# A change to a kernel

A Trainium2 kernel in raw Bass. Each change is traced through the code before it is run; then its result is given, and at the end why.

## The inputs

From the reference program:

~~~python
kernel_name = 'mk_flamingo_gated_d1_seqx_r8_8b3bd0'
~~~

The reference program's inputs, by name, type and shape:

~~~text
x: float32 [2, 256, 256]
ctx_512: float32 [2, 512, 64]
g_xattn: float32 [1]
g_ffn: float32 [1]
L0_xattn_Wq: float32 [256, 256]
L0_xattn_Wkv_expand: float32 [512, 64]
L0_xattn_Wout: float32 [256, 256]
L0_ffn_router_weight: float32 [64, 256]
L0_ffn_gate_up_proj: float32 [64, 256, 192]
L0_ffn_down_proj: float32 [64, 96, 256]
~~~

## The kernel

This version passes the check below. Parts that the changes do not touch are left out, as marked.

~~~python
from contextlib import ExitStack
import concourse.bass as bass
from concourse import mybir
ALU = mybir.AluOpType
ACT = mybir.ActivationFunctionType
AX = mybir.AxisListType
F32 = mybir.dt.float32
BF16 = mybir.dt.bfloat16
F16 = mybir.dt.float16
F32R = mybir.dt.float32r
U32 = mybir.dt.uint32
P = 128
B, S, H = 2, 256, 256
NH, HD, L = 16, 16, 64
E, I, TOPK, CAP = 64, 96, 8, 128
TILES = B * S // P
QT = S // P
# ... lines 18 to 20 left out
QUADS = B * NH // 4
# ... lines 22 to 24 left out
WORK = 4352
XW = H + E
Y_RING = 4
XE_RING = 5
XE_SEMS = 8
# ... lines 30 to 32 left out
NO_TOKEN = TILES * P
NO_ROW = EARLY * CAP
CHUNK = 4
ROUTES = ((0, 1), (2,), (3,))
ROWS = GATHERED * TOPK
RANKS = TILES * TOPK
SINGLES = 9
FIRST_FOUND = 5
FAR = 1024
MAGIC = float(3 << 22)
NOT_CHOSEN = -1e30
# ... lines 44 to 48 left out
def flamingo_moe(nc, x, ctx_kv, g_xattn, g_ffn, wq, wkv, wout, router, gate_up, down, out):
    with ExitStack() as stack:
        def sb(name, shape, dt=F32):
            return stack.enter_context(nc.sbuf_tensor(name, shape, dt))
        def sem(name):
            return stack.enter_context(nc.semaphore(name))
        scores = stack.enter_context(nc.psum_tensor("scores", [P, 4, 512], F32))
        bank = [scores[:, j, :] for j in range(4)]
        bank += [stack.enter_context(nc.psum_tensor(f"bank{i}", [P, 512], F32)) for i in range(4, 8)]
        xn2_dram = nc.dram_tensor("xn2_dram", (TILES * P + 1, XW), F32, kind="Internal").ap()
        ye_dram = nc.dram_tensor("ye_dram", (EARLY * CAP + 1, H), F32, kind="Internal").ap()
        gate_w = sb("gate_w", [P, E, KC * 2 * I])
        down_all = sb("down_all", [P, E, H])
        x_sb = sb("x_sb", [P, TILES, H])
        xn = sb("xn", [P, TILES, H])
# ... lines 64 to 74 left out
        gates = sb("gates", [P, 2])
        parity = sb("parity", [P, 2])
        minus_one = sb("minus_one", [P, 2])
# ... lines 78 to 83 stand in the diff
        logvar = sb("logvar", [P, TILES])
        rstd = sb("rstd", [P, TILES])
        negtop = sb("negtop", [P, TILES])
        rmean = sb("rmean", [P, 1])
        sum8 = sb("sum8", [P, TILES])
        exp8 = sb("exp8", [P, TILES, TOPK])
        share = sb("share", [P, TILES])
        place1 = sb("place1", [P, TILES, E])
        slot_token = sb("slot_token", [P, E], U32)
        row8 = sb("row8", [P, ROWS], U32)
        rT = sb("rT", [P, KC, E])
        expert_far = sb("expert_far", [P, E])
        xe = sb("xe", [P, XE_RING, XW])
        scatter = [sb(f"scatter{b}", [P, TILES * P], F32R) for b in range(2)]
        y_high = [sb(f"y_high{b}", [P, H], F32R) for b in range(2)]
        y_low = [sb(f"y_low{b}", [P, H], F32R) for b in range(2)]
        work = sb("work", [P, WORK])
        def carver(tensor, words):
            used = [0]
            def take(n, dt=F32, parts=P):
                a = tensor[0:parts, used[0]:used[0] + n]
                used[0] += n
                assert used[0] <= words
                return a if dt == F32 else a.bitcast(dt)
            return take
        down_w, zero_row = down_all[0:I], down_all[I:I + 1].rearrange("p e h -> p (e h)")[:, 0:XW]
        reserved = gate_w[:, RESERVED:E, :].rearrange("p e n -> p (e n)")
        reserved_words = (E - RESERVED) * KC * 2 * I
        take = carver(reserved, reserved_words)
# ... lines 113 to 122 left out
        take = carver(reserved, reserved_words)
        take(reserved_words - RANK_CHUNKS * CHUNK * KC * 2 * I)
        rank_expert = take(RANKS * E // 2, F16).rearrange("p (r e) -> p r e", e=E)
        rank_place = [take(TOPK * CAP // 2, F16).rearrange("p (k s) -> p k s", s=CAP) for _ in range(TILES)]
        take = carver(xe[:].rearrange("p r n -> p (r n)"), XE_RING * XW)
        wq_sb = take(KC * H).rearrange("p (o i) -> p o i", o=KC)
        wout_sb = take(KC * H).rearrange("p (o i) -> p o i", o=KC)
        tops = take(2 * QT * P).rearrange("p (y t c) -> p y t c", y=2, t=QT)
        take = carver(work, WORK)
        woT = take(GROUPS * H).rearrange("p (g n) -> p g n", g=GROUPS)
        attT = take(GROUPS * S).rearrange("p (g t) -> p g t", g=GROUPS)
        rden = take(S)
        x1T = take(QT * KC * P).rearrange("p (t k n) -> p t k n", t=QT, k=KC)
        router_sb = take(H, parts=E)
        shifted = [take(S) for _ in range(2)]
        take = carver(work, WORK)
        onehot = [take(TILES * P // 2, F16).rearrange("p (t s) -> p t s", t=TILES) for _ in range(2)]
        y_sb = [take(H) for _ in range(Y_RING)]
# ... lines 141 to 145 left out
        rp = take(TILES * E).rearrange("p (t e) -> p t e", t=TILES)
        rp2 = take(TILES * E).rearrange("p (t e) -> p t e", t=TILES)
        far = take(TILES * E).rearrange("p (t e) -> p t e", t=TILES)
        rselb = take(TILES * E // 2, BF16).rearrange("p (t e) -> p t e", t=TILES)
        top = take(RANKS).rearrange("p (t k) -> p t k", t=TILES)
        far8 = take(RANKS)
# ... lines 152 to 157 stand in the diff
        def xe_of(e):
            if e < XE_RING:
                return xe[:, e, :], 0
            if e < XE_SEMS:
                at = (e - XE_RING) * XW
                return xn[:].rearrange("p t h -> p (t h)")[:, at:at + XW], 0
            at = (e - XE_SEMS) * XW
            return used_gates[:, at:at + XW], used_up(at + XW)
        def weight_of(e):
            return xe_of(e)[0][:, H + e:H + e + 1]
        def row_of(c):
            at = (E - XE_SEMS) * XW + c * H
            return used_gates[:, at:at + H], used_up(at + H)
        def y_bank(e):
            return bank[0 if e % 2 else 2]
        x_in = [sem(f"x_in{b}") for b in range(B)]
        wq_in, ctx_in, wkv_in, wout_in, router_in, gates_in = (
            sem(n) for n in ("wq_in", "ctx_in", "wkv_in", "wout_in", "router_in", "gates_in"))
        gate_w_in, down_w_in = sem("gate_w_in"), sem("down_w_in")
        gate_w_late_in = [sem(f"gate_w_late_in{c}") for c in range((E - RESERVED) // CHUNK)]
        ident_built, eps_built, consts, warm_built = sem("ident_built"), sem("eps_built"), sem("consts"), sem("warm_built")
        parity_built, v_zeroed, k_act, k_dve = sem("parity_built"), sem("v_zeroed"), sem("k_act"), sem("k_dve")
        wkv_turned, ctx_turned, wq_turned, router_turned, wout_turned, xn_turned = (
            sem(n) for n in ("wkv_turned", "ctx_turned", "wq_turned", "router_turned", "wout_turned", "xn_turned"))
        wqT_done, wkvT_done, ctxT_done, woT_done, rT_done = (
            sem(n) for n in ("wqT_done", "wkvT_done", "ctxT_done", "woT_done", "rT_done"))
        xn_done, xnT_act, xnT_dve = sem("xn_done"), sem("xnT_act"), sem("xnT_dve")
        var_done, log_done, rstd_done = sem("var_done"), sem("log_done"), sem("rstd_done")
        k_mm, v_mm, v_done = sem("k_mm"), sem("v_mm"), sem("v_done")
        q_mm, q_act, q_dve = sem("q_mm"), sem("q_act"), sem("q_dve")
        scored, topped, tops_turned, shifted_done = (sem(n) for n in ("scored", "topped", "tops_turned", "shifted_done"))
        scored_again, exped, causal, pv_done = (sem(n) for n in ("scored_again", "exped", "causal", "pv_done"))
        router_centred = sem("router_centred")
        den_logged, rden_done = sem("den_logged"), sem("rden_done")
# ... lines 192 to 197 stand in the diff
        onehot_done, slots_mm, slots_done, rows_ready = (
            sem(n) for n in ("onehot_done", "slots_mm", "slots_done", "rows_ready"))
        places_known, distances, ranked_act, ranked_done, ranked_mm, all_slots = (
            sem(n) for n in ("places_known", "distances", "ranked_act", "ranked_done", "ranked_mm", "all_slots"))
        xe_in = [sem(f"xe_in{i}") for i in range(XE_SEMS)]
        xe_turned, xeT_done, gu_mm, silu_done, hid_done, hid_turned, hT_done, y_mm, y_done = (
            sem(n) for n in ("xe_turned", "xeT_done", "gu_mm", "silu_done", "hid_done", "hid_turned",
                             "hT_done", "y_mm", "y_done"))
        y_out = [sem(f"y_out{i}") for i in range(Y_RING)]
        y_high_done, y_low_done, scatter_done, scattered = (
            sem(n) for n in ("y_high_done", "y_low_done", "scatter_done", "scattered"))
        zero_built, zero_stored = sem("zero_built"), sem("zero_stored")
        row_in = [sem(f"row_in{c}") for c in range(ROWS)]
        shared_done, out_act, out_dve, stored = sem("shared_done"), sem("out_act"), sem("out_dve"), sem("stored")
        dve_step = sem("dve_step")
# ... lines 213 to 217 left out
        def turned_tops_in(i):
            return bank[4 if i == 0 else 7 if i < QUADS - 1 else 0]
# ... lines 220 to 225 left out
            return (bank[7], bank[7], bank[2])[n]
        def turned_in(n):
            return (bank[7], bank[3], bank[4])[n]
# ... lines 229 to 235 stand in the diff
            return spread_in(e) + 2
        def halves(b):
            return b[:].rearrange("p (g t) -> p g t", g=GROUPS)
        block = stack.enter_context(nc.Block())
        @block.sync
        def _(sp):
            def load_x(b):
                sp.dma_start(x_sb[:, QT * b:QT * b + QT, :], x_tiles[:, QT * b:QT * b + QT, :]).then_inc(x_in[b], 16)
            load_x(0)
            sp.dma_start(wq_sb, wq.rearrange("(o p) i -> p o i", p=P)).then_inc(wq_in, 16)
            load_x(1)
            sp.dma_start(wout_sb, wout.rearrange("(o p) i -> p o i", p=P)).then_inc(wout_in, 16)
            sp.dma_start(router_sb, router).then_inc(router_in, 16)
            sp.wait_ge(x_in[0], 16)
            sp.wait_ge(wkv_in, 16)
            sp.wait_ge(ctx_in, 32)
            sp.wait_ge(wq_in, 16)
            sp.wait_ge(x_in[1], 16)
            def load_gate(e, n, signal):
                sp.dma_start(gate_w[:, e:e + n, :].rearrange("p e (c f) -> p e c f", c=KC),
                             gate_up[e:e + n].rearrange("e (c p) f -> p e c f", c=KC)).then_inc(signal, 16)
            for e in range(0, E, CHUNK):
                if e < RESERVED:
                    load_gate(e, CHUNK, gate_w_in)
                sp.dma_start(down_w[:, e:e + CHUNK, :],
                             down[e:e + CHUNK].rearrange("e i h -> i e h")).then_inc(down_w_in, 16)
            sp.wait_ge(zero_built, 1)
# ... lines 263 to 275 stand in the diff
            for e in range(EARLY):
                sp.wait_ge(y_done, e + 1)
                sp.dma_start(ye_dram[e * CAP:e * CAP + CAP, :], y_sb[e % Y_RING]).then_inc(y_out[e % Y_RING], 16)
                late = RESERVED + e - LATE_FROM
                if RESERVED <= late < E:
                    if late == E - RANK_CHUNKS * CHUNK:
                        sp.wait_ge(all_slots, 1)
                    load_gate(late, 1, gate_w_late_in[(late - RESERVED) // CHUNK])
            sp.wait_ge(out_act, 1)
            sp.dma_start(out_tiles[:, 0, :], xn[:, 0, :]).then_inc(stored, 16)
            sp.wait_ge(out_dve, 1)
            sp.dma_start(out_tiles[:, SHARED, :], xn[:, SHARED, :]).then_inc(stored, 16)
            sp.wait_ge(stored, 16 * TILES)
        @block.gpsimd
        def _(pool):
# ... lines 291 to 315 left out
            def count_up(out, pattern, base, per_partition):
                const(pool.iota(out, pattern=pattern, base=base, channel_multiplier=per_partition,
                                allow_small_or_imprecise_dtypes=True))
# ... lines 319 to 324 stand in the diff
            pool.wait_ge(consts, n_consts[0])
            pool.memset(zero_row, 0.0).then_inc(zero_built, 1)
            pool.wait_ge(zero_built, 1)
# ... lines 328 to 334 stand in the diff
            for i in range(QUADS):
                causal_probs(i)
            last_token, last_row = pool.to_reg(NO_TOKEN), pool.to_reg(NO_ROW)
            for t in ROUTES[0]:
# ... lines 339 to 344 stand in the diff
                rows, free_after = xe_of(e)
                if e < SINGLES:
                    pool.wait_ge(slots_done, e + 1)
# ... lines 348 to 351 left out
                if e >= SINGLES:
                    pool.wait_ge(gu_mm, max(free_after, e - LEAD - (e - SINGLES) // GAIN))
                pool.indirect_dma_start(
                    out=rows, out_offset=None, in_=xn2_dram,
                    in_offset=bass.IndirectOffsetOnAxis(ap=slot_token[:, e:e + 1], axis=0),
                    bounds_check=last_token, oob_is_err=False).then_inc(xe_in[e % XE_SEMS], 16)
# ... lines 358 to 360 left out
            for c in range(ROWS):
                rows, free_after = row_of(c)
                pool.wait_ge(gu_mm, max(free_after, min(E, ROWS_FROM + 2 * c // 3)))
                pool.indirect_dma_start(
                    out=rows, out_offset=None, in_=ye_dram,
                    in_offset=bass.IndirectOffsetOnAxis(ap=row8[:, c:c + 1], axis=0),
                    bounds_check=last_row, oob_is_err=False).then_inc(row_in[c], 16)
        @block.tensor
        def _(pe):
# ... lines 370 to 374 left out
            def stay_warm(b, times):
                for _ in range(times):
                    nc.tensor.matmul(b[:], warm[:], warm[:].unsqueeze(1).broadcast_to([P, 4, P]), start=True, stop=True)
# ... lines 378 to 392 left out
            def score(i):
# ... lines 394 to 399 left out
                for qt, cols in enumerate((slice(0, P), slice(P, 3 * P))):
                    for j in range(4):
                        rows, at = slice(HP * j, HP * j + HP), b * S
# ... lines 403 to 407 left out
            def turn_tops(i):
                pe.wait_ge(topped, 2 * i + 2)
                turn_blocks([(tops[:, i % 2, t, :], turned_tops_in(i)[:, t * P:t * P + P]) for t in range(QT)], tops_turned)
            def score_again(i, p):
                b, g, y = quad_of(i)
                pe.wait_ge(shifted_done, i + 1)
                if i or p:
                    pe.wait_ge(exped, 4 * i + 2 * p)
                for kt, cols in enumerate((slice(0, 2 * P), slice(2 * P, 3 * P))):
                    for j in (2 * p, 2 * p + 1):
                        rows, at = slice(HP * j, HP * j + HP), b * S
                        last = nc.tensor.matmul(bank[4 + j % 2][:, cols], kT[rows, y, g, at + kt * P:at + kt * P + P],
                                                shifted[i % 2][rows, kt * P:S], start=(kt == 0), stop=True,
                                                skip_group_check=True)
                        if kt:
# ... lines 423 to 432 stand in the diff
                        last = nc.tensor.matmul(bank[6][HP * j:HP * j + HP, den * S + kt * P:den * S + S], weights,
                                                probT[i % 2][:, j, kt * 2 * P:2 * P + kt * P],
                                                start=(y == 0 and kt == 0 and den == 0),
                                                stop=(y == 1 and kt == 1), skip_group_check=True)
                if kt:
                    last.then_inc(pv_done, 1)
            def project(n):
                pe.wait_ge(attT_done, GROUPS * (1 if n == 0 else B))
                for c, t in enumerate(ROUTES[n]):
                    for g in range(GROUPS):
                        last = nc.tensor.matmul(projected_in(n)[:, c * H:c * H + H], attT[:, g, t % QT * P:t % QT * P + P],
                                                woT[:, g, :], start=(g == 0), stop=(g == GROUPS - 1))
                last.then_inc(projected, 1)
            def turn_x1(n):
                pe.wait_ge(x1_done, n + 1)
                turn_blocks([(x_sb[:, t, k * P:k * P + P], turned_in(n)[:, (c * KC + k) * P:(c * KC + k + 1) * P])
                             for c, t in enumerate(ROUTES[n]) for k in range(KC)], x1_turned)
            def logits(n):
                pe.wait_ge(x1T_done, n + 1)
                for t in ROUTES[n]:
                    for k in range(KC):
                        last = nc.tensor.matmul(logits_of(t), x1T[:, t % QT, k, :], rT[:, k, :],
                                                start=(k == 0), stop=(k == KC - 1))
                last.then_inc(logits_done, 1)
            def count(n):
                pe.wait_ge(selected, n + 1)
                for c, t in enumerate(ROUTES[n]):
                    for q in range(t + 1):
                        last = nc.tensor.matmul(counts_of(n)[:, c, :], earlier[:] if q == t else ones[:],
                                                rselb[:, q, :], start=(q == 0), stop=(q == t))
                last.then_inc(counted, 1)
# ... lines 464 to 477 left out
            pe.wait_ge(xn_done, QT)
# ... lines 479 to 494 left out
            for i in range(QUADS):
# ... lines 496 to 523 left out
                if i == 0:
# ... lines 525 to 531 left out
                    stay_warm(bank[6], 4)
                elif i == 1:
                    for g in range(GROUPS):
                        queries(g, 1, bank[7][:, g * S:g * S + S])
                elif i == 2:
                    values_in(1, bank[7])
                elif i == 3:
# ... lines 539 to 541 left out
                elif i == 4:
# ... lines 543 to 545 left out
                elif i == 5:
                    project(0)
                elif i == 6:
                    turn_x1(0)
                elif i == 7:
                    stay_warm(bank[3], 3)
                    count(0)
                if i:
                    attend(i - 1, 0)
                score_again(i, 1)
                if i:
# ... lines 557 to 579 stand in the diff
                pe.wait_ge(onehot_done, e + 1)
                if e:
                    pe.wait_ge(slots_done, e)
                for t in range(TILES):
                    last = nc.tensor.matmul(bank[0][:, 0:1], onehot[e % 2][:, t, :], ids16[:, t:t + 1],
                                            start=(t == 0), stop=(t == TILES - 1))
                last.then_inc(slots_mm, 1)
            def find_ranked(t):
                if t == 0:
                    pe.wait_ge(ranked_act, 1)
                else:
                    pe.wait_ge(ranked_done, t)
# ... lines 592 to 598 stand in the diff
                if e:
                    pe.wait_ge(xeT_done, e)
                rows = xe_of(e)[0][:, 0:H].rearrange("s (c p) -> s c p", c=KC)
# ... lines 602 to 614 left out
            def scatter_of(e):
# ... lines 616 to 618 left out
                for t in range(SHARED if e < EARLY else TILES):
                    first = t >= SHARED and e == EARLY
                    for part in (0, 1):
                        last = nc.tensor.matmul(bank[6 + t // 2][:, t % 2 * H:t % 2 * H + H],
                                                scatter[e % 2][:, t * P:t * P + P], (y_high, y_low)[part][e % 2][:],
                                                start=(first and t % 2 == 0 and part == 0),
                                                stop=(e == E - 1 and part == 1), skip_group_check=True)
                    if e == E - 1 and t == SHARED - 1:
                        last.then_inc(shared_done, 1)
                last.then_inc(scattered, 1)
            def down_of(e):
                pe.wait_ge(hT_done, e + 1)
                if e >= 2:
                    pe.wait_ge(y_done, e - 1)
                elif e == 1:
                    pe.wait_ge(slots_done, SINGLES)
                nc.tensor.matmul(y_bank(e)[:, 0:H], hT[e % 2], down_w[:, e, :], start=True, stop=True).then_inc(y_mm, 1)
            def turn_hidden(e):
                pe.wait_ge(hid_done, e + 1)
# ... lines 638 to 647 stand in the diff
                if 0 <= s < E:
# ... lines 649 to 658 stand in the diff
                            pe.wait_ge(all_slots, 1)
                        scatter_of(e)
                if 0 <= s - 2 < E:
# ... lines 662 to 667 stand in the diff
        def _(act):
            copy = nc.scalar.copy
            act.dma_start(wkv_sb, wkv.rearrange("(p r) l -> p r l", r=4)).then_inc(wkv_in, 16)
            for b in range(B):
                act.dma_start(ctx_sb[:, QT * b:QT * b + QT, :],
                              ctx_kv[b, 0:S, :].rearrange("(p t) l -> p t l", t=QT)).then_inc(ctx_in, 16)
            nc.scalar.preload_act_table_set("natural_log_exp_and_others")
            def spread(n, tiles):
                act.wait_ge(eps_built, 1)
                act.wait_ge(var_done, n + 1)
                nc.scalar.activation(logvar[:, tiles], mv[:, tiles, 1], ACT.Ln, bias=eps[:]).then_inc(log_done, 1)
                act.wait_ge(log_done, n + 1)
                nc.scalar.activation(rstd[:, tiles], logvar[:, tiles], ACT.Exp, scale=-0.5).then_inc(rstd_done, 1)
            def keys(y, b):
                nc.scalar.activation(kT[:, y, :, b * S:b * S + S], halves(bank[5 + b]), ACT.Identity,
                                     bias=minus_one[:, y:y + 1], scale=parity[:, y:y + 1]).then_inc(k_act, 1)
            def keep_values(b, a):
                v_in = a[:].rearrange("p (t h d) -> p t h d", t=QT, d=HD)
                for y in range(2):
                    copy(v_sb[:, QT * b:QT * b + QT, y::2, y * HD:y * HD + HD], v_in[:, :, y::2, :]).then_inc(v_done, 1)
            def queries(y, b, into, a):
                nc.scalar.activation(into, a, ACT.Copy, scale=parity[:, y:y + 1]).then_inc(q_act, 1)
# ... lines 690 to 693 left out
            spread(0, slice(0, QT))
            act.wait_ge(wq_turned, 1)
            nc.scalar.activation(wqT.rearrange("p k n -> p (k n)"), bank[4][:], ACT.Copy,
                                 scale=float(HD) ** -0.5).then_inc(wqT_done, 1)
# ... lines 698 to 712 left out
            def exps(i, p):
                if i >= 2 and p == 0:
                    act.wait_ge(pv_done, i - 1)
                for j in (2 * p, 2 * p + 1):
                    act.wait_ge(scored_again, 4 * i + j + 1)
                    nc.scalar.activation(probT[i % 2][:, j, :], bank[4 + j % 2][:, 0:3 * P], ACT.Exp).then_inc(exped, 1)
            def invert_sums(pair):
                act.wait_ge(pv_done, 2 * pair + 2)
                if pair:
                    act.wait_ge(attT_done, pair)
                nc.scalar.activation(rden, bank[6][:, S:2 * S], ACT.Ln).then_inc(den_logged, 1)
                act.wait_ge(den_logged, pair + 1)
                nc.scalar.activation(rden, rden, ACT.Exp, scale=-1.0).then_inc(rden_done, 1)
            def keep_x1T(n):
                act.wait_ge(x1_turned, n + 1)
                tiles = slice(0, QT) if n == 0 else slice(n - 1, n)
                wide = len(ROUTES[n]) * KC * P
                copy(x1T[:, tiles].rearrange("p t k n -> p (t k n)"), turned_in(n)[:, 0:wide]).then_inc(x1T_done, 1)
            def exp_logits(n):
# ... lines 732 to 738 stand in the diff
            for i in range(QUADS):
                if i >= 3 and i % 2:
                    invert_sums(i // 2 - 1)
                if i == 6:
                    spread(2, slice(0, QT))
# ... lines 744 to 747 left out
                elif i == 1:
# ... lines 749 to 751 left out
                elif i == 2:
                    act.wait_ge(v_mm, 2)
                    keep_values(1, bank[7])
                elif i == 3:
# ... lines 756 to 758 left out
                    nc.scalar.activation(tgates[:], gates[:], ACT.Exp, scale=2.0).then_inc(gates_exped, 1)
                elif i == 4:
                    act.wait_ge(router_turned, 1)
                    copy(rT[:].rearrange("p k n -> p (k n)"), bank[7][:, 0:KC * E]).then_inc(rT_done, 1)
                elif i == 6:
                    keep_x1T(0)
# ... lines 765 to 784 stand in the diff
                    act.wait_ge(xe_turned, e + 1)
                    if e >= 2:
                        act.wait_ge(gu_mm, e - 1)
                    copy(xeT[e % 2].rearrange("p k t -> p (k t)"), bank[1][:, 0:KC * P]).then_inc(xeT_done, 1)
                if 0 <= s < E:
# ... lines 790 to 793 left out
                    nc.scalar.activation(sil[e % 2], bank[3 + e % 2][:, 0:I], ACT.Silu).then_inc(silu_done, 1)
                if 0 <= s - 2 < E:
# ... lines 796 to 800 left out
                    nc.scalar.activation(y_sb[e % Y_RING], y_bank(e)[:, 0:H], ACT.Copy,
                                         scale=weight_of(e)).then_inc(y_done, 1)
# ... lines 803 to 809 left out
            for t in range(SHARED):
                copy(xn[:, t, :], bank[6][:, t * H:t * H + H]).then_inc(out_act, 1)
            act.wait_ge(out_act, 2)
            act.dma_start(out_tiles[:, 1, :], xn[:, 1, :]).then_inc(stored, 16)
            act.wait_ge(out_dve, 2)
            act.dma_start(out_tiles[:, SHARED + 1, :], xn[:, SHARED + 1, :]).then_inc(stored, 16)
        @block.vector
        def _(dve):
            v = nc.vector
            steps = [0]
            def then(ins):
                steps[0] += 1
                ins.then_inc(dve_step, 1)
                dve.wait_ge(dve_step, steps[0])
# ... lines 824 to 837 left out
            def moments(tiles):
                for t in tiles:
                    last = v.bn_stats(stats[:, t, :], x_sb[:, t, :])
                then(last)
                for t in tiles:
                    last = v.bn_aggr(mv[:, t, :], stats[:, t, :])
                last.then_inc(var_done, 1)
            def normalise(n, tiles, signal):
                dve.wait_ge(rstd_done, n + 1)
                for t in tiles:
                    v.tensor_scalar(xn[:, t, :], x_sb[:, t, :], mv[:, t, 0:1], rstd[:, t:t + 1],
                                    ALU.subtract, ALU.mult).then_inc(signal, 1)
# ... lines 850 to 864 left out
            def normalise_values(pair):
# ... lines 866 to 868 left out
                v.tensor_tensor(attT[:, pair % GROUPS, :], bank[6][:, 0:S], rden, ALU.mult).then_inc(attT_done, 1)
# ... lines 870 to 877 left out
            def queries(g, a):
                v.tensor_scalar(qT[:, 0, g, 0:S], a, parity[:, 0:1], None, ALU.mult).then_inc(q_dve, 1)
            def keys(y, b):
                v.tensor_scalar(kT[:, y, :, b * S:b * S + S], halves(bank[5 + b]), parity[:, y:y + 1],
                                minus_one[:, y:y + 1], ALU.mult, ALU.add).then_inc(k_dve, 1)
# ... lines 883 to 886 left out
            normalise(1, range(QT, TILES), xn_done)
# ... lines 888 to 890 left out
            def open_gates():
                dve.wait_ge(gates_exped, 1)
                then(v.tensor_scalar(tgates[:], tgates[:], 1.0, None, ALU.add))
                then(v.reciprocal(tgates[:], tgates[:]))
                v.tensor_scalar(tgates[:], tgates[:], -2.0, 1.0, ALU.mult, ALU.add).then_inc(tanh_done, 1)
            def centre_router():
                dve.wait_ge(router_in, 16)
                then(v.tensor_reduce(rmean[0:E], router_sb, AX.X, ALU.add))
                then(v.tensor_scalar(rmean[0:E], rmean[0:E], 1.0 / H, None, ALU.mult))
                v.tensor_scalar(router_sb, router_sb, rmean[0:E], None, ALU.subtract).then_inc(router_centred, 1)
            def residual(n):
                dve.wait_ge(tanh_done, 1)
                dve.wait_ge(projected, n + 1)
                for c, t in enumerate(ROUTES[n]):
# ... lines 905 to 913 stand in the diff
                for t in ROUTES[n]:
                    last = v.max(top[:, t, :], logits_of(t))
                then(last)
# ... lines 917 to 932 stand in the diff
                tiles = tiles_of(n)
                dve.wait_ge(selected, n + 1)
                then(v.tensor_tensor(far[:, tiles, :], rselb[:, tiles, :],
                                     expert_far[:].unsqueeze(1).broadcast_to([P, len(ROUTES[n]), E]), ALU.mult))
            def place(n):
                tiles = tiles_of(n)
                dve.wait_ge(counted, n + 1)
                v.scalar_tensor_tensor(out=place1[:, tiles, :], in0=counts_of(n), scalar=1.0, in1=rselb[:, tiles, :],
                                       op0=ALU.add, op1=ALU.mult).then_inc(placed, 1)
            def rank_experts(b):
                tiles, ranks = slice(QT * b, QT * b + QT), slice(QT * b * TOPK, QT * (b + 1) * TOPK)
                dve.wait_ge(placed, 1 if b == 0 else len(ROUTES))
                then(v.tensor_tensor(far[:, tiles, :], far[:, tiles, :], place1[:, tiles, :], ALU.subtract))
                for t in range(QT * b, QT * b + QT):
                    last = v.max(far8[:, t * TOPK:t * TOPK + TOPK], far[:, t, :])
                then(last)
                then(v.tensor_scalar(up8[:, ranks], far8[:, ranks], 1.0 / FAR, 0.2495, ALU.mult, ALU.add))
                then(v.tensor_scalar(up8[:, ranks], up8[:, ranks], MAGIC, -MAGIC, ALU.add, ALU.add))
                v.scalar_tensor_tensor(out=place8[:, ranks], in0=up8[:, ranks], scalar=float(FAR),
                                       in1=far8[:, ranks], op0=ALU.mult, op1=ALU.subtract).then_inc(places_known, 1)
                dve.wait_ge(places_known, b + 1)
            def mark_experts(b, part):
                t = QT * b + part
                ranks = slice(t * TOPK, t * TOPK + TOPK)
                then(v.tensor_tensor(rank_expert[:, ranks, :], expert_up[:].unsqueeze(1).broadcast_to([P, TOPK, E]),
                                     up8[:, ranks].unsqueeze(2).broadcast_to([P, TOPK, E]), ALU.is_equal))
                then(v.tensor_scalar(rank_expert[:, ranks, :], rank_expert[:, ranks, :], ids[:, t:t + 1], None, ALU.mult))
# ... lines 960 to 963 left out
            def read_ranked():
                dve.wait_ge(ranked_mm, TILES)
                v.tensor_scalar(slot_token[:, SINGLES:E], bank[7][:, TILES * E + SINGLES:TILES * E + E],
                                float(NO_TOKEN), None, ALU.add).then_inc(all_slots, 1)
            def find_rows():
                up, place_in = up8[:, SHARED * TOPK:RANKS], place8[:, SHARED * TOPK:RANKS]
                past, row = past8[:, 0:ROWS], far8[:, SHARED * TOPK:RANKS]
                v.tensor_scalar(past, place_in, float(CAP), float(NO_ROW), ALU.is_gt, ALU.mult)
                then(v.scalar_tensor_tensor(out=row, in0=up, scalar=-float(CAP), in1=place_in, op0=ALU.mult, op1=ALU.add))
                then(v.scalar_tensor_tensor(out=row, in0=row, scalar=float(E * CAP - 1), in1=past,
                                            op0=ALU.add, op1=ALU.max))
                v.tensor_scalar(row8[:], row, float(NO_ROW), None, ALU.min).then_inc(rows_ready, 1)
            def add_row(c):
                t = SHARED + c // TOPK
                dve.wait_ge(row_in[c], 16)
                then(v.tensor_tensor(x_sb[:, t, :], x_sb[:, t, :], row_of(c)[0], ALU.add))
            for i in range(QUADS):
# ... lines 981 to 984 left out
                if i == 6:
                    normalise(2, ROUTES[0], xn2_done)
                if i >= 3 and i % 2:
                    normalise_values(i // 2 - 1)
                if i + 1 < QUADS:
                    find_tops(i + 1)
                if i == 2:
                    centre_router()
                if i == 4:
# ... lines 994 to 1022 stand in the diff
                for t in range(TILES):
                    last = v.tensor_scalar(onehot[e % 2][:, t, :], slot1[:], place1[:, t, e:e + 1], None, ALU.is_equal)
                last.then_inc(onehot_done, 1)
            def read_slots(e):
                dve.wait_ge(slots_mm, e + 1)
                v.tensor_scalar(slot_token[:, e:e + 1], bank[0][:, 0:1], float(NO_TOKEN), None,
                                ALU.add).then_inc(slots_done, 1)
            dve.wait_ge(placed, len(ROUTES))
            def hide(e):
                dve.wait_ge(silu_done, e + 1)
                if e >= 2:
                    dve.wait_ge(hid_turned, e - 1)
                v.tensor_tensor(hid[e % 2], sil[e % 2], bank[3 + e % 2][:, I:2 * I], ALU.mult).then_inc(hid_done, 1)
            for e in range(FIRST_FOUND):
# ... lines 1037 to 1065 stand in the diff
                elif s == 20:
                    find_rows()
                for e in range(E):
# ... lines 1069 to 1075 left out
                    dve.wait_ge(y_done, e + 1)
                    v.tensor_copy(y_high[e % 2][:], y_sb[e % Y_RING]).then_inc(y_high_done, 1)
                    dve.wait_ge(y_high_done, e + 1)
                    v.tensor_tensor(y_low[e % 2][:], y_sb[e % Y_RING], y_high[e % 2][:].bitcast(F32),
                                    ALU.subtract).then_inc(y_low_done, 1)
# ... lines 1081 to 1084 left out
            for t in range(SHARED, TILES):
                v.tensor_tensor(xn[:, t, :], bank[6 + t // 2][:, t % 2 * H:t % 2 * H + H], x_sb[:, t, :],
# ... lines 1087 to 1089 left out
_OUTS = [((B, S, H), 'float32')]
# ... lines 1091 to 1108 left out
~~~

## The check

Each version is built for the chip and then run in the instruction-level simulator with its race detector on. The run must end, and the outputs must be finite and agree with the reference within bounds. A version can fail by a data race, a semaphore race, a deadlock, NaN or inf, wrong values, a read of memory that it has not written, or a refusal by the build. The simulator fills memory that was never written with NaN and refuses most reads of bytes that still belong to an earlier tile.

## Change 1, to the kernel above

~~~diff
--- before.py
+++ after.py
@@ -78,6 +78,7 @@
         warm = sb("warm", [P, P], BF16)
         tgates = sb("tgates", [P, 2])
         eps = sb("eps", [P, 1])
+        no_token = sb("no_token", [P, 1], U32)
         one = sb("one", [P, 1])
         stats = sb("stats", [P, TILES, 6])
         mv = sb("mv", [P, TILES, 2])
@@ -152,6 +153,9 @@
         up8 = take(RANKS)
         place8 = take(RANKS)
         past8 = take(RANKS)
+        take = carver(work, WORK)
+        take(2048)
+        unread = take(XW)
         used_gates = gate_w[:].rearrange("p e n -> p (e n)")
         def used_up(word):
             return (word - 1) // (KC * 2 * I) + 1
@@ -192,6 +196,8 @@
         attT_done, projected, x1_done = (sem(n) for n in ("attT_done", "projected", "x1_done"))
         gates_exped, tanh_done = sem("gates_exped"), sem("tanh_done")
         xn2_done, xn2_stored, xn2_first_stored = sem("xn2_done"), sem("xn2_stored"), sem("xn2_first_stored")
+        unread_in, xn2_pool, weighted_pool = sem("unread_in"), sem("xn2_pool"), sem("weighted_pool")
+        summed, share_done = sem("summed"), sem("share_done")
         x1_turned, x1T_done, logits_done = sem("x1_turned"), sem("x1T_done"), sem("logits_done")
         top_done, logits_exped, selected, counted, placed, weighted = (
             sem(n) for n in ("top_done", "logits_exped", "selected", "counted", "placed", "weighted"))
@@ -229,7 +235,7 @@
         def tiles_of(n):
             return slice(ROUTES[n][0], ROUTES[n][-1] + 1)
         def found_in(s):
-            return {0: (5,), 1: (6,), 2: (7, 8)}.get(s, ())
+            return (FIRST_FOUND + s - 1,) if 1 <= s <= SINGLES - FIRST_FOUND else ()
         def spread_in(e):
             return e + (4 if e < 8 else 3 if e < 16 else 2)
         def scattered_in(e):
@@ -263,13 +269,16 @@
             sp.dma_start(xn2_dram[NO_TOKEN:NO_TOKEN + 1, :], zero_row).then_inc(zero_stored, 16)
             sp.dma_start(ye_dram[NO_ROW:NO_ROW + 1, :], zero_row[:, 0:H]).then_inc(zero_stored, 16)
             def store_weights(n):
-                sp.wait_ge(weighted, n + 1)
+                if n == 0:
+                    sp.wait_ge(weighted, 1)
+                else:
+                    sp.wait_ge(weighted_pool, n)
                 tiles = tiles_of(n)
                 sp.dma_start(xn2_dram[tiles.start * P:tiles.stop * P, H:XW].rearrange("(t p) e -> p t e", p=P),
                              rp[:, tiles, :]).then_inc(xn2_stored, 16)
             store_weights(0)
             for t in range(QT, TILES):
-                sp.wait_ge(xn2_done, t + 1)
+                sp.wait_ge(xn2_pool, t - QT + 1)
                 sp.dma_start(xn2_dram[t * P:t * P + P, 0:H], xn[:, t, :]).then_inc(xn2_stored, 16)
             store_weights(1)
             store_weights(2)
@@ -319,6 +328,7 @@
             count_up(slot1[:], [[1, P]], 1, 0)
             count_up(ids[:], [[P, TILES]], -NO_TOKEN, 1)
             count_up(ids16[:], [[P, TILES]], -NO_TOKEN, 1)
+            count_up(no_token[:], [[0, 1]], NO_TOKEN, 0)
             count_up(tokens[:], [[1, TILES * P]], 0, 0)
             count_up(expert_up[:], [[-1, E]], E, 0)
             count_up(expert_far[:], [[-FAR, E]], E * FAR, 0)
@@ -328,7 +338,7 @@
             def causal_probs(i):
                 for p in range(2):
                     pool.wait_ge(exped, 4 * i + 2 * p + 2)
-                    for c in (0, 2):
+                    for c in (2, 0) if p == 0 else (0, 2):
                         part = probT[i % 2][:, 2 * p:2 * p + 2, c * P:c * P + P]
                         pool.affine_select(out=part, in_=part, compare_op=ALU.is_ge, fill=0.0, base=0,
                                            pattern=[[0, 2], [1, P]], channel_multiplier=-1).then_inc(causal, 1)
@@ -339,6 +349,20 @@
                 pool.wait_ge(xn2_done, t + 1)
                 pool.dma_start(xn2_dram[t * P:t * P + P, 0:H], xn[:, t, :]).then_inc(xn2_first_stored, 16)
             pool.wait_ge(zero_stored, 32)
+            pool.indirect_dma_start(
+                out=unread, out_offset=None, in_=xn2_dram,
+                in_offset=bass.IndirectOffsetOnAxis(ap=no_token[:], axis=0),
+                bounds_check=last_token, oob_is_err=False).then_inc(unread_in, 16)
+            pool.wait_ge(rstd_done, 4)
+            for t in range(QT, TILES):
+                pool.tensor_scalar(xn[:, t, :], x_sb[:, t, :], mv[:, t, 0:1], rstd[:, t:t + 1],
+                                   ALU.subtract, ALU.mult).then_inc(xn2_pool, 1)
+            pool.wait_ge(share_done, 1)
+            for t in range(QT, TILES):
+                pool.wait_ge(logits_exped, t + 1)
+                pool.tensor_scalar(rp[:, t, :], rp[:, t, :], share[:, t:t + 1], tgates[:, 1:2],
+                                   ALU.mult, ALU.mult).then_inc(weighted_pool, 1)
+            pool.wait_ge(unread_in, 16)
             pool.wait_ge(xn2_first_stored, 16 * QT)
             pool.wait_ge(xn2_stored, 16 * (QT + len(ROUTES)))
             for e in range(E):
@@ -423,10 +447,9 @@
                             last.then_inc(scored_again, 1)
             def attend(i, kt):
                 b, g, y = quad_of(i)
-                if kt == 0:
-                    pe.wait_ge(causal, 4 * i + 4)
-                    if y == 0 and i:
-                        pe.wait_ge(attT_done, i // 2)
+                pe.wait_ge(causal, 4 * i + 3 + kt)
+                if kt == 0 and y == 0 and i:
+                    pe.wait_ge(attT_done, i // 2)
                 for den in (0, 1):
                     for j in range(4):
                         weights = ones_of[:, y, :] if den else v_sb[:, QT * b + kt, 8 * g + 2 * j + y, :]
@@ -557,23 +580,24 @@
                     attend(i - 1, 1)
                 if i == 6:
                     logits(0)
-            stay_warm(bank[3], 8)
+            stay_warm(bank[3], 4)
             attend(QUADS - 1, 0)
             attend(QUADS - 1, 1)
             stay_warm(bank[3], 6)
             project(1)
             project(2)
-            pe.wait_ge(exped, 4 * QUADS)
-            stay_warm(bank[5], 6)
             turn_x1(1)
+            stay_warm(bank[1], 2)
+            turn_x1(2)
             logits(1)
-            turn_x1(2)
+            stay_warm(bank[1], 2)
             logits(2)
-            for n in (1, 2):
-                count(n)
+            stay_warm(bank[1], 3)
+            count(1)
             for t in range(SHARED):
                 nc.tensor.matmul(bank[6][:, t * H:t * H + H], ident[:], x_sb[:, t, :], start=(t == 0), stop=False,
                                  skip_group_check=True)
+            count(2)
             pe.wait_ge(gate_w_in, 16 * (RESERVED // CHUNK))
             pe.wait_ge(down_w_in, 16 * (E // CHUNK))
             def find_slots(e):
@@ -592,7 +616,7 @@
                 for k in range(TOPK):
                     r = t * TOPK + k
                     last = nc.tensor.matmul(bank[7][:, TILES * E:TILES * E + E], rank_place[t][:, k, :],
-                                            rank_expert[:, r, :], start=(r == 0), stop=(r == RANKS - 1))
+                                            rank_expert[:, r, :], start=(t == 1 and k == 0), stop=(r == RANKS - 1))
                 last.then_inc(ranked_mm, 1)
             def turn_rows(e):
                 pe.wait_ge(xe_in[e % XE_SEMS], 16 * (e // XE_SEMS) + 16)
@@ -638,10 +662,13 @@
                 if e:
                     pe.wait_ge(hT_done, e)
                 nc.tensor.transpose(bank[5][0:I, 0:P], hid[e % 2], ident[:]).then_inc(hid_turned, 1)
-            stay_warm(bank[0], 5)
+            find_ranked(1)
+            stay_warm(bank[1], 2)
             for e in range(FIRST_FOUND):
                 find_slots(e)
-                stay_warm(bank[4], 2)
+                if e + 1 < FIRST_FOUND:
+                    stay_warm(bank[4], 2)
+            find_ranked(0)
             for s in range(-1, E + 4):
                 if s + 1 < E and s:
                     turn_rows(s + 1)
@@ -649,10 +676,6 @@
                     gate_up_of(s)
                 if s == 0:
                     turn_rows(s + 1)
-                for e in found_in(s):
-                    find_slots(e)
-                if s in (1, 3, 4, 5):
-                    find_ranked((1, 3, 4, 5).index(s))
                 for e in range(E):
                     if scattered_in(e) == s and s < E:
                         if e == EARLY:
@@ -662,6 +685,10 @@
                     down_of(s - 2)
                 if 0 <= s - 1 < E:
                     turn_hidden(s - 1)
+                for e in found_in(s):
+                    find_slots(e)
+                if s in (4, 5):
+                    find_ranked(s - 2)
                 if s >= E:
                     scatter_of(s - 4)
         @block.scalar
@@ -732,7 +759,7 @@
                 act.wait_ge(top_done, n + 1)
                 for t in ROUTES[n]:
                     nc.scalar.activation(exp8[:, t, :], top[:, t, :], ACT.Exp, bias=negtop[:, t:t + 1],
-                                         scale=rstd[:, t:t + 1], accum_out=sum8[:, t:t + 1])
+                                         scale=rstd[:, t:t + 1], accum_out=sum8[:, t:t + 1]).then_inc(summed, 1)
                 for t in ROUTES[n]:
                     nc.scalar.activation(rp[:, t, :], logits_of(t), ACT.Exp, bias=negtop[:, t:t + 1],
                                          scale=rstd[:, t:t + 1]).then_inc(logits_exped, 1)
@@ -765,20 +792,20 @@
                 elif i == 7:
                     exp_logits(0)
                 exps(i, 1)
+            invert_sums(QUADS // 2 - 1)
+            for n in (1, 2):
+                keep_x1T(n)
+            spread(3, slice(QT, TILES))
+            for n in (1, 2):
+                exp_logits(n)
+            nc.scalar.preload_act_table(ACT.Silu)
             act.wait_ge(places_known, 1)
             act.wait_ge(consts, n_consts[0])
             for k in range(TOPK):
                 nc.scalar.activation(rank_place[0][:, k, :], slot1[:], ACT.Abs, bias=place8[:, k:k + 1],
                                      scale=-1.0).then_inc(distances, 1)
-            invert_sums(QUADS // 2 - 1)
             act.wait_ge(distances, TOPK)
             nc.scalar.activation(rank_place[0], rank_place[0], ACT.Relu, bias=one[:], scale=-1.0).then_inc(ranked_act, 1)
-            for n in (1, 2):
-                keep_x1T(n)
-                spread(2 + n, tiles_of(n))
-            for n in (1, 2):
-                exp_logits(n)
-            nc.scalar.preload_act_table(ACT.Silu)
             for s in range(-1, E + 3):
                 if s + 1 < E:
                     e = s + 1
@@ -905,9 +932,9 @@
                     last = v.scalar_tensor_tensor(out=x_sb[:, t, :], in0=projected_in(n)[:, c * H:c * H + H],
                                                   scalar=tgates[:, 0:1], in1=x_sb[:, t, :], op0=ALU.mult, op1=ALU.add)
                 last.then_inc(x1_done, 1)
-            def spread_of(n):
+            def spread_of(n, tiles):
                 dve.wait_ge(x1_done, n + 1)
-                moments(ROUTES[n])
+                moments(tiles)
             def choose(n):
                 dve.wait_ge(logits_done, n + 1)
                 tiles = tiles_of(n)
@@ -917,16 +944,15 @@
                 for t in ROUTES[n]:
                     last = v.match_replace(rp2[:, t, :], top[:, t, :], logits_of(t), NOT_CHOSEN)
                 then(last)
-                v.tensor_scalar(rselb[:, tiles, :], rp2[:, tiles, :], NOT_CHOSEN, None, ALU.is_le).then_inc(selected, 1)
-                dve.wait_ge(rstd_done, n + 3)
+                dve.wait_ge(rstd_done, min(n, 1) + 3)
                 for t in ROUTES[n]:
                     last = v.tensor_scalar(negtop[:, t:t + 1], top[:, t, 0:1], rstd[:, t:t + 1], -1.0, ALU.mult, ALU.mult)
                 last.then_inc(top_done, 1)
-            def weigh(n):
-                tiles = tiles_of(n)
-                dve.wait_ge(logits_exped, tiles.stop)
-                then(v.reciprocal(share[:, tiles], sum8[:, tiles]))
-                for t in ROUTES[n]:
+                v.tensor_scalar(rselb[:, tiles, :], rp2[:, tiles, :], NOT_CHOSEN, None, ALU.is_le).then_inc(selected, 1)
+            def weigh():
+                dve.wait_ge(logits_exped, QT)
+                then(v.reciprocal(share[:, 0:QT], sum8[:, 0:QT]))
+                for t in ROUTES[0]:
                     last = v.tensor_scalar(rp[:, t, :], rp[:, t, :], share[:, t:t + 1], tgates[:, 1:2], ALU.mult, ALU.mult)
                 last.then_inc(weighted, 1)
             def count_far(n):
@@ -994,29 +1020,27 @@
                     open_gates()
                 if i == 5:
                     residual(0)
-                    spread_of(0)
+                    spread_of(0, ROUTES[0])
                 if i == 7:
                     dve.wait_ge(consts, n_consts[0])
                     choose(0)
                     count_far(0)
                     place(0)
-                    weigh(0)
+                    weigh()
                     rank_experts(0)
                     mark_experts(0, 0)
                     mark_experts(0, 1)
             normalise_values(QUADS // 2 - 1)
             mark_places(1)
             residual(1)
-            spread_of(1)
             residual(2)
+            spread_of(2, range(QT, TILES))
             choose(1)
-            spread_of(2)
-            normalise(3, ROUTES[1], xn2_done)
             choose(2)
-            normalise(4, ROUTES[2], xn2_done)
-            for n in (1, 2):
-                place(n)
-                weigh(n)
+            place(1)
+            dve.wait_ge(summed, TILES)
+            v.reciprocal(share[:, QT:TILES], sum8[:, QT:TILES]).then_inc(share_done, 1)
+            place(2)
             def mark_slots(e):
                 if e >= 2:
                     dve.wait_ge(slots_mm, e - 1)
@@ -1037,29 +1061,29 @@
                 mark_slots(e)
                 if e != 1:
                     read_slots(max(e - 1, 0))
+            read_slots(FIRST_FOUND - 1)
             for n in (1, 2):
                 count_far(n)
             rank_experts(1)
-            read_slots(FIRST_FOUND - 1)
             for s in range(E + 3):
                 if s < E:
                     hide(s)
                 if s == 0:
                     mark_slots(5)
                     mark_slots(6)
+                elif s == 1:
                     read_slots(5)
-                elif s == 1:
+                    mark_slots(7)
+                    mark_experts(1, 0)
+                elif s == 2:
                     read_slots(6)
-                    mark_slots(7)
                     mark_slots(8)
-                elif s == 2:
+                    mark_experts(1, 1)
+                elif s == 3:
                     read_slots(7)
-                    read_slots(8)
-                    mark_experts(1, 0)
-                elif s == 3:
-                    mark_experts(1, 1)
                     mark_places(2)
                 elif s == 4:
+                    read_slots(8)
                     mark_places(3)
                 elif s == 5:
                     read_ranked()
~~~

### Trace

1. Hunks in the diff's order.
   - New SBUF tensor `no_token`; `unread` carved over `work` words 2048 to 2368.
   - New semaphores `unread_in`, `xn2_pool`, `weighted_pool`, `summed`, `share_done`.
   - `found_in` now gives one expert per step.
   - sync: `store_weights(1)` and `(2)`, and the stores of `xn` tiles 2 and 3, wait for Pool's counts.
   - Pool: the `no_token` iota, the order of the causal columns, a dummy gather, and the normalising and weighing of tiles 2 and 3.
   - : `attend` waits per half; the tail projects, turns, takes logits and counts in a new order; the ranked group starts at t=1; `find_ranked(1)` and `(0)` move ahead of the expert loop; `find_slots` moves to after `down_of` and `turn_hidden`.
   - ACT: `summed` increments; `invert_sums`, one `spread(3, ...)` and the table preload move.
   - DVE: `spread_of`, `choose` and `weigh` change; slot reading and marking are spread over s = 0 to 4.

2. `attend`: the wait is `causal >= 4*i+3+kt`. Pool makes four increments per quad, in the order (p0,c2), (p0,c0), (p1,c0), (p1,c2). With kt=0 the matmul reads columns 0 to 255 of all four j. Column block 0 is done for p0 at the second increment and for p1 at the third, and block 1 is never masked. With kt=1 it reads columns 256 to 383, complete at the fourth. Quad 0 waits for 3 then 4, quad 7 for 31 then 32. The p0 exps are covered because Pool waited for them, and the p1 exps likewise before the third increment. This closes.

3. PE tail: the wait `exped >= 32` is gone. Can `turn_x1(2)` write bank 4 while ACT's last exps read it? `turn_x1(2)` waits for `x1_done` 3, which follows `projected` 3. `project(1)` waits for `attT_done` 4, which needs `pv_done` 8, and the last `attend` waits for `causal` 32, after `exped` 32. The chain closes.

4. Statistics: `spread_of(2, range(2,4))` raises `var_done` to its fourth value, ACT's `spread(3, ...)` waits for 4, and `rstd_done` becomes 4. `choose(1)` and `choose(2)` wait for `min(n,1)+3` = 4. Pool waits for 4 as well. The spreads are n = 0, 1 (in an omitted part, as `normalise(1, ...)` implies), 2 and 3. The counts agree.

5. Pool weighing: `share_done` follows `summed >= 4`, one increment per tile. Pool then waits for `logits_exped` 3 and 4 and scales `rp[:, 2]` and `rp[:, 3]`. The operands are SBUF fp32, so no PSUM is touched. `store_weights(1)` waits for `weighted_pool` 1, `(2)` for 2. sync waits for `xn2_pool` 1 and 2 in turn. `no_token` is written before the gather, since Pool waits for `consts` first. The gather fetches the zero row after `zero_stored` 32. Whether words 2048 to 2368 of `work` still hold live attention data depends on the attention carve. By sum, `woT` takes GROUPS*256, `attT` GROUPS*256 and `rden` 256; with GROUPS=2 that is 1280, `x1T` then occupies 1280 to 1792, or 2304 with both tiles counted at 2*2*128 = 512, so it ends at 1792; `router_sb` ends at 2048 and `shifted` begins at 2048. `shifted` is last read by `score_again(7, 1)`, which precedes `exped` 32, and Pool has passed that. This closes.

6. `find_ranked` order: t=1 waits for `ranked_done` 1 and starts the group; t=0 waits for `ranked_act`, follows with start false, and t=2, 3 come at s = 4 and 5. The last r is 31 at t=3, so the stop is right. Does `find_ranked(1)` in bank 7 meet a DVE or ACT read of logits or counts there? `logits_of` and `counts_of` are in left-out lines, so this stays undecided.

7. Slots before the loop: DVE marks 0 to 4 and reads 0 to 4, so `slots_done` reaches 5 and `slots_mm` 5. PE runs `find_slots(0..4)` with the matching waits. This closes.

8. Slots in the loop, for PE. The new expression gives s=1 → (5,), s=2 → (6,), s=3 → (7,), s=4 → (8,). The order inside a step is now `down_of(s - 2)`, `turn_hidden(s - 1)`, then `find_slots`.
   - s=1: no `down_of`; `turn_hidden(0)`; `find_slots(5)` waits for `onehot_done` 6 and `slots_done` 5, both met. `slots_mm` 6.
   - s=2: `down_of(0)` has no slot wait; `find_slots(6)` waits for `slots_done` 6, which DVE's `read_slots(5)` at s=1 gives. `slots_mm` 7.
   - s=3: `down_of(1)` is issued before `find_slots(7)`.

9. What does `down_of(1)` wait for? Its unchanged lines are `elif e == 1:` and `pe.wait_ge(slots_done, SINGLES)`, with SINGLES = 9. The wait protects bank 0, which `y_bank(1)` shares with the slot column. The only increment of `slots_done` is in `read_slots(e)`, one each, after `dve.wait_ge(slots_mm, e + 1)`.

10. Run it by hand. When PE stands at `down_of(1)`, it has issued `find_slots(0..6)`, so `slots_mm` = 7. DVE has made `read_slots(0..6)`, so `slots_done` = 7. DVE at s=3 does `hide(3)`, then `read_slots(7)`, which waits for `slots_mm >= 8`. That increment comes from `find_slots(7)`, behind `down_of(1)` on PE's queue, and the ninth from `find_slots(8)` at s=4. PE waits for 9 at a count of 7, and DVE waits for 8 at a count of 7.

11. Does anything else raise either semaphore? `slots_mm` is raised in `find_slots` only and `slots_done` in `read_slots` only, as printed. The old `found_in` placed 7 and 8 at s=2, ahead of `down_of(1)` at s=3, which is why the wait was satisfiable there. The Trainium skill's page "Debugging Trainium Hangs" names an unsatisfiable set of semaphore waits as a usual cause of a kernel hang.

12. Weighing: the bank 7 question of step 6 is only possible and rests on left-out lines. The cycle of steps 8 to 10 is met on every schedule: PE stops at s=3 before the slot matmuls that its own wait needs, and DVE, Pool's later gathers and the stores stop behind it. The forecast is a deadlock.

Verdict before the run: it deadlocks (chance of passing: 3 in 100).

### Result

The version deadlocked.

~~~text
DeadlockException: Deadlock detected!
simulate(): machine quiescent with 12 timeline(s) still parked — deadlock:
  Core 0: PE waits for DVE, DVE waits for PE.
  Core 0: PE is stuck at I-1265 (Matmult, kernel.py:659): slots_done (Sem184) is 7 and must be >= 9. DVE I-3979 (TensorScalarPtr, kernel.py:1052) would add 1, but DVE is stuck at it; 1 more instruction would add to it.
  Core 0: DVE is stuck at I-3979 (TensorScalarPtr, kernel.py:1052): slots_mm (Sem183) is 7 and must be >= 8. PE I-1274 (Matmult, kernel.py:608) would add 1, but comes 7 instructions after I-1265, where PE is stuck; 1 more instruction would add to it.
  Core 0: ACT is stuck at I-2867 (Activation, kernel.py:828): y_mm (Sem207) is 1 and must be >= 2. PE I-1265 (Matmult, kernel.py:659) would add 1, but PE is stuck at it; 62 more instructions would add to it.
  Core 0: SP is stuck at I-102 (DMACopy, kernel.py:287): y_done (Sem208) is 1 and must be >= 2. ACT I-2867 (Activation, kernel.py:828) would add 1, but ACT is stuck at it; 62 more instructions would add to it.
  Core 0: PL is stuck at I-355 (DMACopy, kernel.py:378): slots_done (Sem184) is 7 and must be >= 8. DVE I-3979 (TensorScalarPtr, kernel.py:1052) would add 1, but DVE 
~~~

## Trying a fix

Step 10 found this cycle: PE's `down_of(1)` needs `slots_done` 9 at 7, DVE's `read_slots(7)` needs `slots_mm` 8 at 7. Spread lookups must take turns with `y_bank(1)` and `y_bank(3)` on bank 0: wait for slots 7, then `y_done` 2, then slots 9.

~~~diff
--- before.py
+++ after.py
@@ -605,4 +605,6 @@
                 if e:
                     pe.wait_ge(slots_done, e)
+                if e == 7:
+                    pe.wait_ge(y_done, 2)
                 for t in range(TILES):
                     last = nc.tensor.matmul(bank[0][:, 0:1], onehot[e % 2][:, t, :], ids16[:, t:t + 1],
@@ -655,6 +657,6 @@
                 if e >= 2:
                     pe.wait_ge(y_done, e - 1)
-                elif e == 1:
-                    pe.wait_ge(slots_done, SINGLES)
+                if e in (1, 3):
+                    pe.wait_ge(slots_done, 7 if e == 1 else SINGLES)
                 nc.tensor.matmul(y_bank(e)[:, 0:H], hT[e % 2], down_w[:, e, :], start=True, stop=True).then_inc(y_mm, 1)
             def turn_hidden(e):
~~~

At s=3 `slots_done` is already 7, so `down_of(1)` runs and ACT can raise `y_done` to 2 before `find_slots(7)`. `find_slots(8)` follows at s=4, and DVE's `read_slots(8)` frees bank 0 before `down_of(3)` at s=5. The new wait on ACT is behind no later PE work in printed lines. The main risk is a hidden race or wrong value in the reordered tail, whose bank choices are partly left out. Chance of passing: 82 in 100.

The patched version passed the check.

The pass confirms that the new waits break the cycle and that the order for bank 0 holds in the simulator; the patched version was not run on a chip. It cures the fault and keeps one lookup per step. It adds one dependency: `find_slots(7)` now holds PE's queue until ACT has read `y_bank(1)`. Another place is `found_in`, with slots 7 and 8 at s=2, but then DVE's `read_slots(7)` must move ahead of `hide(3)`, and `read_slots(8)` ahead of `hide(4)`, because `hide(4)` needs PE's `gate_up_of(4)`, which stands behind `down_of(1)`. That version was not run.

## Why change 1 failed

A wait cannot depend on work queued behind it on the same engine; the rule comes from the code and the message. Before the change, `found_in` put experts 7 and 8 at s=2, so all nine lookups stood ahead of `down_of(1)` and one wait for `SINGLES` protected bank 0. A chip would hang too (not run), since the cycle is in the semaphore counts.

The trace in hindsight. The forecast was right, and steps 8 to 10 decided it. One clause of step 5 is false: "or 2304 with both tiles counted". `x1T` is 2*2*128 = 512 words from 1280, so it ends at 1792 only. Step 5 also closed on the attention carve alone; the second carve of `work` has left-out takes before `rp`, so that closure rested on unseen lines. Step 6 left the bank 7 question open on left-out lines. The patched version keeps the same `find_ranked` order and the whole of `unread`, so its pass settles both doubts for the simulator.

To carry over. When producer work is moved later on an engine's queue, recount every wait on that same queue whose target needs the chain the producer starts, here a bank-reuse wait for all nine slot reads.
